# A change to a kernel

A Trainium2 kernel in Tile for eight cores. Each change is traced through the code before it is run; then its result is given, and at the end why.

## The inputs

From the reference program:

~~~python
kernel_name = 'mk_seq_postln_d1_jaxref_r2_eba977'
~~~

The reference program's inputs, by name, type and shape, before any split over the cores:

~~~text
L0_attn_query: bfloat16 [16, 1024, 512]
L0_attn_key_param: bfloat16 [1, 32, 512]
L0_attn_Wq: bfloat16 [512, 512]
L0_attn_bq: bfloat16 [512]
L0_attn_Wk: bfloat16 [512, 512]
L0_attn_bk: bfloat16 [512]
L0_attn_Wv: bfloat16 [512, 512]
L0_attn_bv: bfloat16 [512]
L0_attn_Wo: bfloat16 [512, 512]
L0_attn_bo: bfloat16 [512]
L0_ffn_Win: bfloat16 [512, 64]
L0_ffn_bin_: bfloat16 [64]
L0_ffn_W1: bfloat16 [64, 16]
L0_ffn_b1: bfloat16 [64, 16]
L0_ffn_W2: bfloat16 [64, 16]
L0_ffn_b2: bfloat16 [64]
L0_ffn_Wout: bfloat16 [64, 512]
L0_ffn_bout: bfloat16 [512]
~~~

## The kernel

This version passes the check below.

~~~python
from contextlib import ExitStack
import numpy as np
from concourse import mybir
from concourse.masks import make_identity
from concourse.replica_groups import get_cc_xor_peer_info
BF = mybir.dt.bfloat16
F32 = mybir.dt.float32
I32 = mybir.dt.int32
ALU = mybir.AluOpType
ACTF = mybir.ActivationFunctionType
AX = mybir.AxisListType
ET = mybir.EngineType
R = 8
G = 2
NT = 16
EPS = 1e-5
SCALE = 1.0 / np.sqrt(32.0)
def input_shard_spec():
    return {"L0_attn_query": (("core_a", "core_b", "hbm"), None, None)}
def kernel(tc, ins, outs):
    nc = tc.nc
    x = ins["L0_attn_query"].rearrange("b t d -> (b t) d")
    out = outs[0].rearrange("b t d -> (b t) d")
    GRP = [list(range(8))]
    W = lambda n: (ins[n][:, :] if len(ins[n].shape) == 2 else ins[n][:] if len(ins[n].shape) == 1 else ins[n])
    es = ExitStack()
    cp = es.enter_context(tc.sbuf_pool(name="const", bufs=1))
    dsts = [cp.tile([128, 7, G, 512], BF, name=f"d{r}") for r in range(R)]
    xs = cp.tile([128, NT, 512], BF, name="xs")
    xT = cp.tile([128, 4, 2048], BF, name="xT")
    ident = cp.tile([128, 128], BF, name="ident")
    make_identity(nc, ident[:])
    ones_bf = cp.tile([128, 128], BF, name="ones_bf")
    nc.vector.memset(ones_bf[:], 1.0)
    Wqk = cp.tile([128, 4, 512], BF, name="Wqk")
    crow = cp.tile([1, 512], BF, name="crow")
    Vbd = cp.tile([128, 16, 128], BF, name="Vbd")
    wo = cp.tile([128, 4, 512], BF, name="wo")
    W2c = cp.tile([128, 4, 66], BF, name="W2c")
    boW = cp.tile([1, 66], BF, name="boW")
    boB = cp.tile([128, 512], BF, name="boB")
    WinX = cp.tile([128, 4, 66], BF, name="WinX")
    Dm = cp.tile([128, 9, 65], BF, name="Dm")
    Tc = cp.tile([128, 8, 128], BF, name="Tc")
    Wx = cp.tile([65, 512], BF, name="Wx")
    binc = cp.tile([128, 1], F32, name="binc")
    cst = cp.tile([65, 1], F32, name="cst")
    epsc = cp.tile([128, 1], F32, name="epsc")
    nc.vector.memset(epsc[:], EPS)
    mask = cp.tile([128, 16, 8], F32, name="mask")
    nc.gpsimd.memset(mask[:], 1.0)
    nc.gpsimd.memset(mask[:, :, 0:1], 0.0)
    invk = cp.tile([128, 16, 8], F32, name="invk")
    for j in range(8):
        nc.gpsimd.memset(invk[:, :, j:j + 1], 1.0 / (j + 1))
    wp = es.enter_context(tc.sbuf_pool(name="work", bufs=2))
    pz = es.enter_context(tc.psum_pool(name="pz", bufs=2))
    pt = es.enter_context(tc.psum_pool(name="pt", bufs=2))
    py = es.enter_context(tc.psum_pool(name="py", bufs=3))
    pmx = es.enter_context(tc.psum_pool(name="pmx", bufs=1))
    pm_ = pt
    MX = {}
    def mx(n):
        if n not in MX:
            MX[n] = pmx.tile([128, 512], F32, name="mx", tag="mx")
        return MX[n]
    S = nc.scalar
    V = nc.vector
    T = nc.tensor
    P = nc.gpsimd
    fl = lambda t: t[:].rearrange("p a b -> p (a b)")
    scr = [dsts[r][:].rearrange("p a b c -> p (a b c)") for r in range(R)]
    def big(r, i, n=512):
        return scr[r][:, i * 512:i * 512 + 4 * n].rearrange("p (k n) -> p k n", k=4)
    wk, wq, wv = big(7, 0), big(7, 4), big(7, 8)
    wqT, woT = big(6, 0), big(6, 4)
    win = scr[6][:, 8 * 512:8 * 512 + 256].rearrange("p (k n) -> p k n", k=4)
    KTb = scr[6][:, 9 * 512:10 * 512].rearrange("p (k n) -> p k n", k=4)
    KT = scr[6][:, 10 * 512:11 * 512].rearrange("p (k j n) -> p k j n", k=4, j=4)
    woutb = scr[5][0:64, 0:512]
    kp = scr[5][0:32, 512:1024]
    brow = scr[5][0:16, 1024:1152]
    borow = scr[5][0:1, 1536:2048]
    bvrow = scr[5][0:1, 2048:2560]
    boutr = scr[5][0:1, 2560:3072]
    on512 = scr[5][:, 3072:3200]
    w1b, b1b, w2b = (scr[5][:, 3200 + 8 * i:3208 + 8 * i] for i in range(3))
    binb = scr[5][:, 3232:3233]
    b2b = scr[5][0:64, 3234:3235]
    S.activation(out=epsc[:, :], in_=epsc[:, :], func=ACTF.Sqrt)
    V.memset(epsc[:], EPS)
    nc.sync.dma_start(out=kp, in_=W("L0_attn_key_param")[0, :, :])
    nc.sync.dma_start(out=wk, in_=W("L0_attn_Wk").rearrange("(k p) n -> p k n", p=128))
    for i, n in enumerate(["bq", "bk", "bv", "bo"]):
        S.dma_start(out=brow[4 * i:4 * i + 4, :], in_=W(f"L0_attn_{n}").rearrange("(k p) -> k p", p=128))
    S.dma_start(out=borow, in_=W("L0_attn_bo").rearrange("(o n) -> o n", o=1))
    S.dma_start(out=bvrow, in_=W("L0_attn_bv").rearrange("(o n) -> o n", o=1))
    nc.sync.dma_start(out=wq, in_=W("L0_attn_Wq").rearrange("(k p) n -> p k n", p=128))
    for hg in range(4):
        for b in range(2):
            o = b * 1024 + hg * 256
            nc.sync.dma_start(out=xs[64 * b:64 * b + 64, 4 * hg:4 * hg + 4, :], in_=x[o:o + 256, :].rearrange("(h p) d -> p h d", p=64))
    nc.sync.dma_start(out=wv, in_=W("L0_attn_Wv").rearrange("(k p) n -> p k n", p=128))
    nc.sync.dma_start(out=wo[:], in_=W("L0_attn_Wo").rearrange("(k p) n -> p k n", p=128))
    nc.sync.dma_start(out=win, in_=W("L0_ffn_Win").rearrange("(k p) n -> p k n", p=128))
    nc.sync.dma_start(out=woutb, in_=W("L0_ffn_Wout"))
    nc.sync.dma_start(out=boutr, in_=W("L0_ffn_bout").rearrange("(o n) -> o n", o=1))
    for hf in range(2):
        ps = slice(64 * hf, 64 * hf + 64)
        hs = slice(8 * hf, 8 * hf + 8)
        nc.sync.dma_start(out=w1b[ps, :], in_=W("L0_ffn_W1")[:, hs])
        nc.sync.dma_start(out=b1b[ps, :], in_=W("L0_ffn_b1")[:, hs])
        nc.sync.dma_start(out=w2b[ps, :], in_=W("L0_ffn_W2")[:, hs])
        nc.sync.dma_start(out=binb[ps, :], in_=W("L0_ffn_bin_").rearrange("(p o) -> p o", o=1))
    nc.sync.dma_start(out=b2b, in_=W("L0_ffn_b2").rearrange("(p o) -> p o", o=1))
    def pT(shape, dt=F32, name="pp"):
        return pm_.tile(shape, dt, name=name, tag="t")
    bcol = cp.tile([128, 4, 4], F32, name="bcol")
    bqb = cp.tile([128, 4], BF, name="bqb")
    kpT = cp.tile([128, 4, 32], BF, name="kpT")
    ktf = cp.tile([128, 4, 32], F32, name="ktf")
    V.memset(KTb, 0.0)
    P.memset(Vbd[:], 0.0)
    pk = pT([128, 4, 32], BF)
    for c in range(4):
        T.transpose(out=pk[:, c, :], in_=kp[:, c * 128:(c + 1) * 128], identity=ident[0:32, 0:32])
    V.tensor_copy(out=kpT[:], in_=pk[:])
    pb = pT([128, 16], BF)
    T.transpose(out=pb[:], in_=brow, identity=ident[0:16, 0:16])
    V.tensor_copy(out=fl(bcol), in_=pb[:])
    V.tensor_copy(out=bqb[:], in_=bcol[:, 0, :])
    pkt = pT([128, 4, 32])
    for k in range(4):
        for c in range(4):
            T.matmul(out=pkt[:, k, :], lhsT=wk[:, c, k * 128:(k + 1) * 128], rhs=kpT[:, c, :], start=(c == 0), stop=(c == 3))
    V.tensor_tensor(out=ktf[:], in0=pkt[:], in1=bcol[:, 1, :].unsqueeze(2).to_broadcast([128, 4, 32]), op=ALU.add)
    for h in range(4):
        q = slice(32 * h, 32 * h + 32)
        V.tensor_scalar(out=KTb[q, :, q], in0=ktf[q, :, :], scalar1=float(SCALE), scalar2=None, op0=ALU.mult)
    for k in range(4):
        pw = pt.tile([128, 512], BF, name="pw", tag="t")
        for c in range(4):
            T.transpose(out=pw[:, c * 128:(c + 1) * 128], in_=wq[:, c, k * 128:(k + 1) * 128], identity=ident[:])
        S.copy(out=wqT[:, k, :], in_=pw[:])
    for c in range(4):
        pq = pT([128, 512])
        for k in range(4):
            T.matmul(out=pq[:, k * 128:(k + 1) * 128], lhsT=wqT[:, k, c * 128:(c + 1) * 128], rhs=KTb[:, k, :], start=True, stop=True)
        S.copy(out=Wqk[:, c, :], in_=pq[:])
    pc = pT([1, 512])
    for k in range(4):
        T.matmul(out=pc[:, k * 128:(k + 1) * 128], lhsT=bqb[:, k:k + 1], rhs=KTb[:, k, :], start=True, stop=True)
    S.copy(out=crow[:], in_=pc[:])
    pbb = pT([128, 512])
    T.matmul(out=pbb[:], lhsT=ones_bf[0:1, :], rhs=borow, start=True, stop=True)
    S.copy(out=boB[:], in_=pbb[:])
    for h in range(NT):
        ptx = (pt.tile([128, 4, 128], BF, name="ptx", tag="t") if h % 2 else py.tile([128, 4, 128], BF, name="ptx2", tag="yp"))
        for c in range(4):
            T.transpose(out=ptx[:, c, :], in_=xs[:, h, c * 128:(c + 1) * 128], identity=ident[:])
        (S.copy if h % 3 == 2 else V.tensor_copy)(out=xT[:, :, h * 128:(h + 1) * 128], in_=ptx[:])
    def xbias(lo, hi):
        for h in range(lo, hi):
            P.tensor_tensor(out=xs[:, h, :], in0=xs[:, h, :], in1=boB[:], op=ALU.add)
    xbias(0, 6)
    def prep_v():
        for j in range(4):
            S.copy(out=KT[:, :, j, :], in_=ktf[:])
        pv = pT([128, 16, 32])
        for c in range(4):
            T.matmul(out=fl(pv), lhsT=KT[:, c, :, :].rearrange("p a b -> p (a b)"), rhs=wv[:, c, :], start=(c == 0), stop=False)
        T.matmul(out=fl(pv), lhsT=ones_bf[0:1, :], rhs=bvrow, start=False, stop=True)
        for j in range(4):
            q = slice(32 * j, 32 * j + 32)
            S.copy(out=Vbd[q, :, q], in_=pv[q, :, :])
    def prep_wo():
        for c in range(4):
            pw = pt.tile([128, 512], BF, name="pw", tag="t")
            for k in range(4):
                T.transpose(out=pw[:, k * 128:(k + 1) * 128], in_=wo[:, k, c * 128:(c + 1) * 128], identity=ident[:])
            S.copy(out=woT[:, c, :], in_=pw[:])
    def prep_win():
        V.memset(on512, 1.0 / 512)
        pm = pT([128, 64])
        for c in range(4):
            T.matmul(out=pm[:], lhsT=on512, rhs=win[:, c, :], start=(c == 0), stop=(c == 3))
        V.memset(WinX[:, :, 64:65], 1.0)
        V.memset(WinX[:, :, 65:66], 0.0)
        V.tensor_tensor(out=WinX[:, :, 0:64], in0=win, in1=pm[:].unsqueeze(1).to_broadcast([128, 4, 64]), op=ALU.subtract)
        p2 = pT([128, 4, 65])
        for k in range(4):
            for c in range(4):
                T.matmul(out=p2[:, k, :], lhsT=woT[:, c, k * 128:(k + 1) * 128], rhs=WinX[:, c, 0:65], start=(c == 0), stop=(c == 3))
        S.copy(out=W2c[:, :, 0:65], in_=p2[:])
        V.tensor_tensor(out=W2c[:, :, 65:66], in0=p2[:, :, 64:65], in1=W2c[:, :, 64:65], op=ALU.subtract)
        bob = cp.tile([128, 4], BF, name="bob")
        V.tensor_copy(out=bob[:], in_=bcol[:, 3, :])
        p3 = pT([1, 66])
        for c in range(4):
            T.matmul(out=p3[:], lhsT=bob[:, c:c + 1], rhs=WinX[:, c, :], start=(c == 0), stop=(c == 3))
        V.tensor_copy(out=boW[:], in_=p3[:])
        V.tensor_tensor(out=boW[:, 65:66], in0=p3[:, 64:65], in1=boW[:, 64:65], op=ALU.subtract)
    f8 = lambda name, n=8: cp.tile([128, n], F32, name=name)
    w1f, b1f, w2f, pos, sgn, aw, ws, th, ln, cw = (f8(n) for n in ("w1f", "b1f", "w2f", "pos", "sgn", "aw", "ws", "th", "ln", "cw"))
    aw2 = f8("aw2", 9)
    c0 = f8("c0", 1)
    id2 = cp.tile([128, 65], BF, name="id2")
    chl = cp.tile([128, 2], BF, name="chl")
    def prep_f1():
        P.tensor_copy(out=w1f[:], in_=w1b)
        P.tensor_copy(out=b1f[:], in_=b1b)
        P.tensor_copy(out=w2f[:], in_=w2b)
        P.tensor_copy(out=binc[:], in_=binb)
        P.tensor_scalar(out=pos[:], in0=w1f[:], scalar1=0.0, scalar2=None, op0=ALU.is_ge)
        P.tensor_scalar(out=sgn[:], in0=pos[:], scalar1=2.0, scalar2=-1.0, op0=ALU.mult, op1=ALU.add)
        P.tensor_tensor(out=aw[:], in0=w1f[:], in1=sgn[:], op=ALU.mult)
        P.tensor_scalar(out=aw[:], in0=aw[:], scalar1=1e-6, scalar2=None, op0=ALU.max)
        P.tensor_tensor(out=ws[:], in0=aw[:], in1=sgn[:], op=ALU.mult)
        P.tensor_tensor(out=aw2[:, 0:8], in0=aw[:], in1=w2f[:], op=ALU.mult)
        P.tensor_scalar(out=ln[:], in0=pos[:], scalar1=-1.0, scalar2=None, op0=ALU.add)
        P.tensor_tensor(out=ln[:], in0=ln[:], in1=aw2[:, 0:8], op=ALU.mult)
        P.tensor_tensor(out=cw[:], in0=w2f[:], in1=b1f[:], op=ALU.mult)
        P.tensor_tensor(out=cw[:], in0=cw[:], in1=pos[:], op=ALU.mult)
        P.memset(id2[:, 64:65], 0.0)
        P.tensor_tensor(out=id2[:, 0:64], in0=ident[:, 0:64], in1=ident[:, 64:128], op=ALU.add)
    def prep_f2():
        V.reciprocal(out=ws[:], in_=ws[:])
        V.tensor_reduce(out=aw2[:, 8:9], in_=ln[:], axis=AX.X, op=ALU.add)
        V.tensor_reduce(out=c0[:], in_=cw[:], axis=AX.X, op=ALU.add)
        V.scalar_tensor_tensor(out=th[:], in0=b1f[:], scalar=-1.0, in1=ws[:], op0=ALU.mult, op1=ALU.mult)
        S.copy(out=Tc[:], in_=th[:].unsqueeze(2).to_broadcast([128, 8, 128]))
        for h in range(9):
            P.tensor_scalar(out=Dm[:, h, :], in0=id2[:], scalar1=aw2[:, h:h + 1], scalar2=None, op0=ALU.mult)
        V.tensor_copy(out=chl[:, 0:1], in_=c0[:])
        V.tensor_tensor(out=chl[:, 1:2], in0=c0[:], in1=chl[:, 0:1], op=ALU.subtract)
        pcs = pT([64, 2])
        T.matmul(out=pcs[:], lhsT=id2[:, 0:64], rhs=chl[:], start=True, stop=True)
        V.memset(cst[64:65, :], 1.0)
        V.tensor_tensor(out=cst[0:64, :], in0=pcs[:, 0:1], in1=b2b, op=ALU.add)
        V.tensor_tensor(out=cst[0:64, :], in0=cst[0:64, :], in1=pcs[:, 1:2], op=ALU.add)
    def prep_f3():
        wsum = cp.tile([64, 1], F32, name="wsum")
        bsum = cp.tile([1, 1], F32, name="bsum")
        junkw = wp.tile([128, 512], BF, name="junk", bufs=1)
        S.activation(out=junkw[0:64, :], in_=woutb, func=ACTF.Copy, scale=-1.0 / 512, accum_out=wsum[:])
        S.activation(out=Wx[0:64, :], in_=woutb, func=ACTF.Identity, bias=wsum[:])
        S.activation(out=junkw[0:1, :], in_=boutr, func=ACTF.Copy, scale=-1.0 / 512, accum_out=bsum[:])
        S.activation(out=Wx[64:65, :], in_=boutr, func=ACTF.Identity, bias=bsum[:])
    def newton(d):
        rl = wp.tile([128, 16, 32], F32, name="rl", bufs=1)
        ri = wp.tile([128, 16, 32], F32, name="ri", bufs=1)
        Sm = wp.tile([128, 16], F32, name="nS", bufs=1)
        C = wp.tile([128, 16], F32, name="nC", bufs=1)
        V.tensor_scalar(out=ri[:], in0=d[:], scalar1=0.0, scalar2=None, op0=ALU.is_gt)
        V.tensor_scalar(out=rl[:], in0=d[:], scalar1=0.0, scalar2=None, op0=ALU.max)
        V.tensor_reduce(out=C[:], in_=ri[:], axis=AX.X, op=ALU.add)
        V.tensor_reduce(out=Sm[:], in_=rl[:], axis=AX.X, op=ALU.add)
        V.reciprocal(out=C[:], in_=C[:])
        V.scalar_tensor_tensor(out=Sm[:], in0=Sm[:], scalar=-1.0, in1=C[:], op0=ALU.add, op1=ALU.mult)
        V.tensor_tensor(out=d[:], in0=d[:], in1=Sm[:].unsqueeze(2).to_broadcast([128, 16, 32]), op=ALU.subtract)
    fz = cp.tile([128, 32], F32, name="fz")
    V.memset(fz[:], 0.0)
    LIM = 16.001
    xTj = xT[:].rearrange("p c (n j) -> p c j n", j=16)
    U = [dict() for _ in range(NT)]
    H = [dict() for _ in range(NT)]
    ATs = {}
    def pe_z(n):
        k, jg = n // 4, n % 4
        zp = U[n]["z"] = pz.tile([128, 16, 32], F32, name="zp", tag="z")
        T.matmul(out=zp[:].rearrange("p (j h) s -> p j (h s)", j=4), lhsT=ones_bf[0:1, :], rhs=crow[:, k * 128:(k + 1) * 128].unsqueeze(1).to_broadcast([1, 4, 128]), start=True, stop=False)
        for j in range(4):
            for c in range(4):
                T.matmul(out=zp[:, 4 * j:4 * j + 4, :].rearrange("p a b -> p (a b)"), lhsT=xTj[:, c, 4 * jg + j, :], rhs=Wqk[:, c, k * 128:(k + 1) * 128], start=False, stop=(j == 3 and c == 3))
    def dve_max(n, lo, hi):
        if lo == 0:
            U[n]["t8"] = wp.tile([128, 16, 8], F32, name="t8")
        for h in range(lo, hi):
            V.max(out=U[n]["t8"][:, h, :], in_=U[n]["z"][:, h, :])
    def dve_tau(n, i):
        if i == 0:
            U[n]["cum"] = wp.tile([128, 16, 8], F32, name="cum")
        cum = U[n]["cum"]
        if i == 0:
            V.tensor_tensor_scan(out=fl(cum), data0=fl(mask), data1=fl(U[n]["t8"]), initial=0.0, op0=ALU.mult, op1=ALU.add)
        elif i == 1:
            V.scalar_tensor_tensor(out=fl(cum), in0=fl(cum), scalar=-1.0, in1=fl(invk), op0=ALU.add, op1=ALU.mult)
        else:
            tau = U[n]["tau"] = wp.tile([128, 16], F32, name="tau")
            V.tensor_reduce(out=tau[:], in_=cum[:], axis=AX.X, op=ALU.max)
    def dve_d(n):
        d = U[n]["d"] = wp.tile([128, 16, 32], F32, name="d", bufs=4)
        V.tensor_tensor(out=d[:].rearrange("p (h j) s -> p j h s", h=4), in0=U[n]["z"][:].rearrange("p (j h) s -> p j h s", j=4), in1=U[n]["tau"][:].rearrange("p (j h) -> p j h", j=4).unsqueeze(3).to_broadcast([128, 4, 4, 32]), op=ALU.subtract)
    def act_relu(n):
        A = U[n]["A"] = wp.tile([128, 4, 4, 32], BF, name="A", bufs=4)
        U[n]["Av"] = A[:].rearrange("p h j s -> p (h j s)")
        U[n]["dv"] = fl(U[n]["d"])
        U[n]["T"] = wp.tile([128, 1], F32, name="T", bufs=4)
        S.activation(out=U[n]["Av"], in_=U[n]["dv"], func=ACTF.Relu, accum_out=U[n]["T"][:])
    def dve_bad(n):
        bad = U[n]["bad"] = wp.tile([128, 2], BF, name="bad")
        for i, k in enumerate((n - 1, n - 2)):
            if 0 <= k < NT:
                V.tensor_scalar(out=bad[:, i:i + 1], in0=U[k]["T"][:], scalar1=LIM, scalar2=(256.0 if i else 1.0), op0=ALU.is_gt, op1=ALU.mult)
    def pe_flag(n):
        U[n]["pf"] = mx(n)[0:1, 0:1]
        ks = [i for i, k in enumerate((n - 1, n - 2)) if 0 <= k < NT]
        for i in ks:
            T.matmul(out=U[n]["pf"], lhsT=ones_bf[:, 0:1], rhs=U[n]["bad"][:, i:i + 1], start=(i == ks[0]), stop=(i == ks[-1]))
    def act_fi(n):
        U[n]["fi"] = wp.tile([1, 1], I32, name="fi")
        S.copy(out=U[n]["fi"][:], in_=U[n]["pf"])
    def finish(d, Av, dv):
        for _ in range(2):
            newton(d)
        V.tensor_scalar(out=Av, in0=dv, scalar1=0.0, scalar2=0.0, op0=ALU.max, op1=ALU.add, accum_out=fz[:, 0:1])
        fy = wp.tile([128, 32], F32, name="fy", bufs=1)
        V.transpose(out=fy[:], in_=fz[:])
        fm = wp.tile([128, 1], F32, name="fm", bufs=1)
        V.tensor_reduce(out=fm[:], in_=fy[:], axis=AX.X, op=ALU.max)
        fq = wp.tile([1, 4], F32, name="fq", bufs=1)
        for b in range(4):
            V.tensor_copy(out=fq[:, b:b + 1], in_=fm[32 * b:32 * b + 1, :])
        f1 = wp.tile([1, 1], F32, name="f1", bufs=1)
        V.tensor_reduce(out=f1[:], in_=fq[:], axis=AX.X, op=ALU.max)
        fi2 = wp.tile([1, 1], I32, name="fi2", bufs=1)
        V.tensor_scalar(out=fi2[:], in0=f1[:], scalar1=LIM, scalar2=None, op0=ALU.is_gt)
        rv2 = V.value_load(fi2[0:1, 0:1], min_val=0, max_val=1)
        with tc.If(rv2 > 0, preferred_fallthrough_block=False):
            for _ in range(20):
                newton(d)
            V.tensor_scalar(out=Av, in0=dv, scalar1=0.0, scalar2=None, op0=ALU.max)
    def dve_if(n):
        rv = V.value_load(U[n]["fi"][0:1, 0:1], min_val=0, max_val=128 * 257)
        with tc.If(rv > 0):
            k = n - 1
            if k < NT:
                newton(U[k]["d"])
                V.tensor_scalar(out=U[k]["Av"], in0=U[k]["dv"], scalar1=0.0, scalar2=0.0, op0=ALU.max, op1=ALU.add, accum_out=U[k]["T"][:])
            k = n - 2
            if k >= 0:
                with tc.If(rv > 255, preferred_fallthrough_block=False):
                    finish(U[k]["d"], U[k]["Av"], U[k]["dv"])
    def pe_AT(n):
        k, jg = n // 4, n % 4
        pta = U[n]["pta"] = pt.tile([128, 4, 128], BF, name="pta", tag="t")
        for h in range(4):
            T.transpose(out=pta[:, h, :], in_=U[n]["A"][:, h, :, :].rearrange("p j s -> p (j s)"), identity=ident[:])
    def act_AT(n):
        k, jg = n // 4, n % 4
        if jg == 0:
            ATs[k] = wp.tile([128, 4, 4, 128], BF, name="AT")
        S.copy(out=ATs[k][:, :, jg, :], in_=U[n]["pta"][:])
    def pe_OT(h):
        po = H[h]["po"] = pt.tile([128, 512], F32, name="po", tag="t")
        for jg in range(4):
            T.matmul(out=po[:, jg * 128:(jg + 1) * 128], lhsT=Vbd[:, h, :], rhs=ATs[h // 4][:, h % 4, jg, :].rearrange("p (n b l) -> p b n l", b=2, l=4), start=True, stop=True)
    def act_OT(h):
        OT = H[h]["OT"] = wp.tile([128, 4, 128], BF, name="OT")
        (V.tensor_copy if h >= 12 else S.copy)(out=fl(OT), in_=H[h]["po"][:])
    def pe_s(h):
        OT = H[h]["OT"]
        o = 4 + 66 * (h % 2)
        ps = H[h]["ps"] = mx(SL)[:, o:o + 66]
        for c in range(4):
            T.matmul(out=ps, lhsT=xT[:, c, h * 128:(h + 1) * 128], rhs=WinX[:, c, :], start=(c == 0), stop=False)
        for c in range(4):
            T.matmul(out=ps, lhsT=OT[:, c, :], rhs=W2c[:, c, :], start=False, stop=False)
        T.matmul(out=ps, lhsT=ones_bf[0:1, :], rhs=boW[:], start=False, stop=True)
    def pe_y(h):
        OT = H[h]["OT"]
        yp = H[h]["yp"] = (pz.tile([128, 512], F32, name="yz", tag="z") if h in (13, 15) else py.tile([128, 512], F32, name="yp", tag="yp"))
        T.matmul(out=yp[:], lhsT=ident[:], rhs=xs[:, h, :], start=True, stop=False)
        for c in range(4):
            T.matmul(out=yp[:], lhsT=OT[:, c, :], rhs=wo[:, c, :], start=False, stop=(c == 3))
    def dve_nm(h):
        H[h]["nm"] = wp.tile([128, 1], F32, name="nm", bufs=6)
        sj = wp.tile([128, 2], F32, name="sj")
        V.tensor_scalar(out=sj[:], in0=H[h]["ps"][:, 64:66], scalar1=-1.0 / 512, scalar2=0.0, op0=ALU.mult, op1=ALU.add, accum_out=H[h]["nm"][:])
        H[h]["sr"] = wp.tile([128, 64], F32, name="sr", bufs=4)
        V.tensor_copy(out=H[h]["sr"][:], in_=H[h]["ps"][:, 0:64])
    def act_sq1(h):
        H[h]["q1"] = wp.tile([128, 1], F32, name="q1", bufs=4)
        junk = wp.tile([128, 512], BF, name="junk", bufs=1)
        S.activation(out=junk[:], in_=H[h]["yp"][:], func=ACTF.Square, bias=H[h]["nm"][:], accum_out=H[h]["q1"][:])
    def act_sqrt1(h):
        H[h]["stdc"] = wp.tile([128, 65], BF, name="stdc", bufs=4)
        S.activation(out=H[h]["stdc"][:], in_=H[h]["q1"][:].to_broadcast([128, 65]), func=ACTF.Sqrt, scale=1.0 / 512, bias=epsc[:])
    def dve_r1(h):
        H[h]["r1"] = wp.tile([128, 1], F32, name="r1", bufs=4)
        V.reciprocal(out=H[h]["r1"][:], in_=H[h]["stdc"][:, 0:1])
        H[h]["e2"] = wp.tile([128, 1], F32, name="e2", bufs=5)
        V.tensor_scalar(out=H[h]["e2"][:], in0=H[h]["q1"][:], scalar1=EPS / 512, scalar2=EPS * EPS, op0=ALU.mult, op1=ALU.add)
    def act_sn(h):
        sn = H[h]["sn"] = wp.tile([128, 2, 64], BF, name="sn")
        sb = H[h]["sr"][:].unsqueeze(1).to_broadcast([128, 2, 64])
        if h >= 12:
            V.tensor_scalar(out=sn[:], in0=sb, scalar1=H[h]["r1"][:], scalar2=None, op0=ALU.mult)
        else:
            S.activation(out=sn[:], in_=sb, func=ACTF.Copy, scale=H[h]["r1"][:])
    def pe_sT(h):
        H[h]["pst"] = pm_.tile([128, 2, 128], BF, name="pst", tag="t")
        T.transpose(out=H[h]["pst"][:, 0, :], in_=H[h]["sn"][:].rearrange("p a b -> p (a b)"), identity=ident[:])
        T.transpose(out=H[h]["pst"][0:65, 1, :], in_=H[h]["stdc"][:], identity=ident[:])
    def act_sT(h):
        H[h]["sT"] = wp.tile([128, 128], BF, name="sT")
        if h >= 12:
            V.tensor_scalar(out=H[h]["sT"][:], in0=H[h]["pst"][:, 0, :], scalar1=binc[:], scalar2=None, op0=ALU.add)
        else:
            S.activation(out=H[h]["sT"][:], in_=H[h]["pst"][:, 0, :], func=ACTF.Identity, bias=binc[:])
        H[h]["stdB"] = wp.tile([65, 128], BF, name="stdB", bufs=3)
        S.copy(out=H[h]["stdB"][:], in_=H[h]["pst"][0:65, 1, :])
    def dve_u(h):
        u = H[h]["u"] = wp.tile([128, 8, 128], BF, name="u", bufs=1)
        V.tensor_tensor(out=u[:], in0=H[h]["sT"][:].unsqueeze(1).to_broadcast([128, 8, 128]), in1=Tc[:], op=ALU.max)
    def pe_g(h):
        o = 140 + 128 * (h % 2)
        pg = H[h]["pg"] = mx(SL)[0:65, o:o + 128]
        T.matmul(out=pg, lhsT=Dm[:, 8, :], rhs=H[h]["sT"][:], start=True, stop=False)
        for i in range(8):
            T.matmul(out=pg, lhsT=Dm[:, i, :], rhs=H[h]["u"][:, i, :], start=False, stop=(i == 7))
    def dve_g(h):
        gT = H[h]["gT"] = wp.tile([65, 128], BF, name="gT")
        V.scalar_tensor_tensor(out=gT[:], in0=H[h]["pg"], scalar=cst[:], in1=H[h]["stdB"][:], op0=ALU.add, op1=ALU.mult)
    def pe_f(h):
        T.matmul(out=H[h]["yp"][:], lhsT=H[h]["gT"][:], rhs=Wx[:], start=False, stop=True, skip_group_check=True)
    def act_sq2(h):
        H[h]["q2"] = wp.tile([128, 1], F32, name="q2", bufs=4)
        junk = wp.tile([128, 512], BF, name="junk", bufs=1)
        S.activation(out=junk[:], in_=H[h]["yp"][:], func=ACTF.Square, bias=H[h]["nm"][:], accum_out=H[h]["q2"][:])
        S.activation(out=H[h]["q2"][:], in_=H[h]["q2"][:], func=ACTF.Sqrt, scale=1.0 / 512, bias=H[h]["e2"][:])
    def dve_r2(h):
        H[h]["r2"] = wp.tile([128, 1], F32, name="r2")
        V.reciprocal(out=H[h]["r2"][:], in_=H[h]["q2"][:])
        H[h]["nr"] = wp.tile([128, 1], F32, name="nr")
        V.tensor_tensor(out=H[h]["nr"][:], in0=H[h]["nm"][:], in1=H[h]["r2"][:], op=ALU.mult)
    def act_out(h):
        if h % 2 and h >= 12:
            V.tensor_scalar(out=xs[:, h, :], in0=H[h]["yp"][:], scalar1=H[h]["r2"][:], scalar2=H[h]["nr"][:], op0=ALU.mult, op1=ALU.add)
        else:
            S.activation(out=xs[:, h, :], in_=H[h]["yp"][:], func=ACTF.Identity, scale=H[h]["r2"][:], bias=H[h]["nr"][:])
    def on(f, i, *a):
        if 0 <= i < NT:
            f(i, *a)
    HS = {n: [n - 6] for n in range(6, 18)}
    HS[18] = [12, 13]
    HS[19] = [14, 15]
    U += [dict(), dict()]
    def every(f, hs):
        for h in hs:
            f(h)
    def upto(f, i, hi, *a):
        if 1 <= i < hi:
            f(i, *a)
    with tc.manual_schedule(engines={ET.PE, ET.Activation, ET.DVE}):
        pe_z(0)
        for n in range(23):
            SL = n
            ha, hb, hc, hd = (HS.get(n - i, []) for i in range(4))
            every(pe_g, hc)
            every(pe_OT, ha)
            on(act_relu, n - 1)
            every(act_sqrt1, hb)
            every(act_OT, ha)
            on(dve_max, n, 0, 3)
            every(dve_r2, hd)
            upto(dve_bad, n, NT + 2)
            upto(pe_flag, n, NT + 2)
            every(act_out, hd)
            on(dve_max, n, 3, 16)
            every(dve_r1, hb)
            every(dve_g, hc)
            upto(act_fi, n, NT + 2)
            every(act_sn, hb)
            on(pe_z, n + 1)
            every(pe_sT, hb)
            every(act_sT, hb)
            on(dve_tau, n, 0)
            every(pe_f, hc)
            every(act_sq2, hc)
            every(pe_s, ha)
            every(pe_y, ha)
            on(dve_tau, n, 1)
            every(dve_nm, ha)
            on(dve_tau, n, 2)
            every(act_sq1, ha)
            on(dve_d, n)
            upto(dve_if, n, NT + 2)
            every(dve_u, hb)
            on(pe_AT, n - 2)
            on(act_AT, n - 2)
            if n == 0:
                prep_f1()
                prep_v()
            elif n == 1:
                prep_wo()
            elif n == 2:
                prep_win()
            elif n == 3:
                prep_f2()
                xbias(6, NT)
            elif n == 4:
                prep_f3()
    with tc.collective(replica_groups=GRP, sems=R, shared_outs=[d[:] for d in dsts]) as cc:
        for arm in tc.SwitchCoreId([ET.Pool], n=128):
            rank = arm.logical % 8
            for r in range(R):
                if rank == 0:
                    tot = 0
                    for s in range(1, 8):
                        tot += bin(get_cc_xor_peer_info(arm.logical + s, s, node_id_4=arm.node_id_4).peer_dma_mask).count("1")
                    cc.wait_entry_barrier(synchronizes=[])
                    cc.wait_inc(cc.sems[r], tot, acquire=[dsts[r][:]])
                else:
                    p = get_cc_xor_peer_info(arm.logical, rank, node_id_4=arm.node_id_4)
                    cc.remote_dma(dsts[r][:, rank - 1, :, :], xs[:, 2 * r:2 * r + 2, :], remote_sem=cc.sems[r], pid=p.peer_pid, routing_id=p.peer_routing_id, dma_engine_mask=p.peer_dma_mask)
    for arm in tc.SwitchCoreId([ET.SP], n=128):
        if arm.logical % 8 != 0:
            continue
        for r in range(R):
            for s in range(8):
                for b in range(2):
                    o = s * 2048 + b * 1024 + r * G * 64
                    src = xs[64 * b:64 * b + 64, 2 * r:2 * r + 2, :] if s == 0 else dsts[r][64 * b:64 * b + 64, s - 1, :, :]
                    nc.sync.dma_start(out=out[o:o + G * 64, :].rearrange("(g p) d -> p g d", p=64), in_=src)
    es.close()
~~~

## The check

Each version is built for the chip and then run in the instruction-level simulator with its race detector on. The run must end, and the outputs must be finite and agree with the reference within bounds. A version can fail by a data race, a semaphore race, a deadlock, NaN or inf, wrong values, a read of memory that it has not written, or a refusal by the build. The simulator fills memory that was never written with NaN and refuses most reads of bytes that still belong to an earlier tile. Tile gives a tile its slot at its first write; tiles of one tag take their slots in the order in which the code first writes them, while other ready work may be reordered; a deadlock over slots is found when the kernel is built.

## Change 1, to the kernel above

~~~diff
--- before.py
+++ after.py
@@ -459,13 +459,13 @@
             ha, hb, hc, hd = (HS.get(n - i, []) for i in range(4))
             every(pe_g, hc)
             every(pe_OT, ha)
-            on(act_relu, n - 1)
+            every(act_sq1, hb)
             every(act_sqrt1, hb)
-            every(act_OT, ha)
             on(dve_max, n, 0, 3)
             every(dve_r2, hd)
             upto(dve_bad, n, NT + 2)
             upto(pe_flag, n, NT + 2)
+            every(act_OT, ha)
             every(act_out, hd)
             on(dve_max, n, 3, 16)
             every(dve_r1, hb)
@@ -481,12 +481,12 @@
             every(pe_s, ha)
             every(pe_y, ha)
             on(dve_tau, n, 1)
-            every(dve_nm, ha)
             on(dve_tau, n, 2)
-            every(act_sq1, ha)
             on(dve_d, n)
+            on(act_relu, n)
             upto(dve_if, n, NT + 2)
             every(dve_u, hb)
+            every(dve_nm, ha)
             on(pe_AT, n - 2)
             on(act_AT, n - 2)
             if n == 0:
~~~

### Trace

1. The diff, in order.
 - Top of the body: `on(act_relu, n - 1)` leaves; `every(act_sq1, hb)` enters before `act_sqrt1` (tags q1, junk; PSUM yp).
 - `every(act_OT, ha)` moves below `pe_flag` (PSUM po of tag t, SBUF OT).
 - `every(dve_nm, ha)` moves from between the `dve_tau` calls to after `dve_u` (reads ps in the mx bank; writes nm, sj, sr).
 - `every(act_sq1, ha)` leaves the end.
 - `on(act_relu, n)` enters after `dve_d` (tags A, T, d).

2. Does the earlier relu lose a trip or read too soon? `act_relu(n)` reads `U[n]["d"]`, written by `dve_d(n)` on the line above. Trips 0..15 all run. `dve_bad(n)` reads T of n-1 and n-2, written in earlier trips: at n=1 T(0), at n=16 T(15) and T(14). A, d and T have 4 slots. A(8) needs A(4) free, whose last reader `pe_AT(4)` ran in trip 6. T(4)'s last reader is in trip 6, and d(4)'s last use is in `dve_if(6)`. Closed.

3. Does `act_sq1(hb)` have its inputs? At n=7 hb=[0]; yp(0) and nm(0) come from trip 6. The PE next writes yp(0) in `pe_f(hc)` at n=8. q1 is written immediately before `act_sqrt1` reads it. The last heads, 14 and 15, are squared at n=20, inside range(23). Closed by `for n in range(23)`.

4. Can `act_OT` lower down starve tag t, which has 2 slots? At n=18 ha=[12,13], so two po tiles fill both. The PE work between is `pe_flag`, which writes mx, and `pe_z`, which writes pz. The next tag-t tile is pst in `pe_sT(hb)`, after `act_OT` in the text. For heads from 12 on, `act_OT` is a DVE copy behind `dve_max`, `dve_r2` and `dve_bad`, whose inputs come from earlier trips. `pe_s` and `pe_y` follow it. Closed.

5. `dve_nm` after `dve_u`, middle trip n=10: ha=[4], hb=[3], hc=[2]. mx(10) is first written by `pe_g(2)`, then holds flag and ps(4). DVE runs `dve_u(3)` and then `dve_nm(4)`. u has `bufs=1`; u(3) needs u(2) released by `pe_g(2)`, which ran at the top of trip 10. No wait on a later trip. `pe_g(3)` in trip 11 first-writes mx(11), and `pmx` has `bufs=1`, so it waits for `dve_nm(4)`, which DVE reaches. Closed for one head per trip.

6. Trips with two heads: `HS[18] = [12, 13]`, `HS[19] = [14, 15]`. At n=19 ha=[14,15], hb=[12,13], hc=[11]. `every(dve_u, hb)` runs `dve_u(12)` and `dve_u(13)`, both in the single slot of `name="u", bufs=1`. u(12) takes it after `pe_g(11)` at the top of trip 19. u(13) needs u(12) released, and the only reader of u(12) is `pe_g(12)`, issued as hc at n=20. So DVE stands at `dve_u(13)` until the PE performs `pe_g(12)`.

7. Can the PE perform `pe_g(12)` then? Its output is `mx(SL)[0:65, o:o + 128]` with SL=20. That is a new tile, since `if n not in MX` allocates one per trip, and pe_g is its first write. The one mx slot belongs to mx(19), holding `pg` of head 11, and ps of heads 14 and 15 from `pe_s` in trip 19. mx(19) is released after its last reader, `V.tensor_scalar(... in0=H[h]["ps"][:, 64:66] ...)` and the sr copy in `dve_nm(14)` and `dve_nm(15)`.

8. Those reads now stand after `every(dve_u, hb)` on DVE. `tc.manual_schedule(engines={ET.PE, ET.Activation, ET.DVE})` names both engines and keeps them in written order; the Trainium skill's PSUM page also gives VectorE's queue as strict FIFO. The cycle: `dve_u(13)` waits for `pe_g(12)`; `pe_g(12)` waits for mx(19) to be released; that waits for `dve_nm(14)`, which is queued behind `dve_u(13)`.

9. Was the cycle absent before? There, `every(dve_nm, ha)` preceded `dve_u`, so mx(19) was free when DVE reached u(13), and the PE could go on into trip 20. Could another mx slot help? `pmx` has `bufs=1` and all mx tiles share `tag="mx"`. Could `pe_g(12)` come earlier in PE order? It is the first PE work of trip 20, and nothing precedes it but trip 19's finished matmuls. The cycle stands.

10. Remaining places: nm (6 slots), sr and q1 (4) all have room. The moved reads keep their producers earlier in text, so no unwritten read or wrong value appears.

11. Forecast: the cycle over the u and mx slots at n=19 depends on no data and occurs on every schedule that keeps the written order. It should be found at build, before any simulation, as a deadlock.

Verdict before the run: it deadlocks (chance of passing: 3 in 100).

### Result

The version deadlocked.

~~~text
concourse.bass_interp.DeadlockException: Deadlock detected!
Tile u_7084 (needed by I-7085, InstTensorTensor from kernel.py::415) is waiting for a slot of tag 'u' (without tag= or offset=, a tile's tag is its name) of pool 'work' (bufs=1); all of that tag's slots are held by u_7082.
Tile mx_7096 (needed by I-7097, InstMatmult from kernel.py::419) is waiting for a slot of tag 'mx' (without tag= or offset=, a tile's tag is its name) of pool 'pmx' (bufs=1); all of that tag's slots are held by mx_6980.
If the tiles on a line above must be live at the same time, raise bufs= for their tag or give some of them another tag.
Core 0, ins I-7088, InstTensorScalarPtr from kernel.py::379 deadlocked waiting for instruction I-7085, InstTensorTensor from kernel.py::415 to start in instruction I-7088
Core 0, ins I-7090, InstTensorCopy from kernel.py::381 deadlocked waiting for instruction I-7088, InstTensorScalarPtr from kernel.py::379 to start in instruction I-7090
Core 0, ins I-7093, InstTensorScalarPtr from kernel.py::379 deadlocked waiting for instruction I-7088, InstTensorScalarPtr from kernel.py::379 to start in instruction I-7093
Core 0, ins I-7093, InstTensorScalarPtr from kernel.py::379 deadlocked waiting for instruction I-7090, InstTensorCopy from kernel.py::381 to start in instruction I-7093
Core 0, ins I-7095, InstTensorCopy from kernel.py::381 deadlocked waiting for instruction I-7093, InstTensorScalarPtr from kernel.py::379 to start in instruction I-7095
Core 0, ins I-7095, InstTensorCopy from kernel.py::381 deadlocked waiting for instruction I-7090, InstTensorCopy from kernel.py::381 to start in instruction I-7095
Core 0, ins I-7098, InstMatmult from kernel.py::421 deadlocked waiting for instruction I-7097, InstMatmult from kernel.py::419 to start in instruction I-7098
Core 0, ins I-7099, InstMatmult from kernel.py::421 deadlocked waiting for instruction I-7098, InstMatmult from kernel.py::421 to start in instruction I-7099
[cut]
~~~

## Trying a fix

Steps 6 to 8 found this fault: u_7084 (I-7085) waits for u_7082, mx_7096 (I-7097) for mx_6980, and the `dve_nm` reads, from I-7088, for I-7085. The repair must release mx before DVE reaches the second `dve_u`; reordering those calls needs no more SBUF.

~~~diff
--- before.py
+++ after.py
@@ -486,6 +486,6 @@
             on(act_relu, n)
             upto(dve_if, n, NT + 2)
+            every(dve_nm, ha)
             every(dve_u, hb)
-            every(dve_nm, ha)
             on(pe_AT, n - 2)
             on(act_AT, n - 2)
~~~

At n=19 `dve_nm(14)` and `dve_nm(15)` now free the mx slot before DVE waits at `dve_u(13)`, so `pe_g(12)` can run and free u. `dve_nm` waits only for `pe_s`, whose inputs stand earlier. Slot counts and SBUF totals stay as they were; `act_sq1` still finds nm from the trip before. The risk left is a fault of the moved `act_OT` or `act_relu` that the build error hid; the slots recounted for them suffice. Chance of passing: 93 in 100.

The patched version passed the check.

The run confirms the diagnosis and that `act_relu`, `act_sq1` and `act_OT` pass where the change put them; the patched version was not run on a chip. The patch cures the fault, giving up only the place of `dve_nm` behind `dve_u`. A second slot for u is another place to mend, so the release of mx before the second `dve_u` is not the only possible repair. In the forecast, "`dve_nm` waits only for `pe_s`" is false: its nm, sj and sr tiles also wait for slots, which earlier trips release.

## Why change 1 failed

The deciding rule is that a tile waits at its first write until a slot of its tag is released by the last use of the tile that holds it. The message states both slot waits, and `tc.manual_schedule` fixes the order behind them.

In the passing kernel `every(dve_nm, ha)` stood before `every(dve_u, hb)`, so the mx slot was released before DVE could block on u, even in the trips with two heads.

On a chip. The build stops while the instructions are being ordered, so no program exists and nothing reaches a chip.

The trace in hindsight. Steps 6 to 8 decided it, and step 9 gave the right protection in the passing kernel. The message prints no head or trip numbers, so heads 12 and 13 at n=19 rest on `HS`, which the trace counted correctly. Recounted: A, d, T, sr and q1 have `bufs=4`, nm has 6, u and mx have 1. Step 4 names work that does not run at n=18: `pe_flag` and `dve_bad` stop after n=17, `dve_max` stops after n=15 and the last `pe_z` is issued at n=14, so there only `dve_r2` stands on DVE between `pe_OT` and the copy. Its conclusion that tag t does not starve still holds. The patched version passes with the moves of `act_relu`, `act_sq1` and `act_OT` in place, which agrees with steps 2 to 4 under the check. It keeps `dve_nm` behind `dve_d`, which agrees with step 10.

To carry over. When the last use of a tile is moved behind a first write to another tile on a manually ordered engine, check in every trip what that write waits for. If its slot is freed only by work that itself needs the slot of the first tile, the two waits close a cycle. Here that happens only where `dve_u` runs for two heads with one slot and `dve_nm` follows in the same trip.
